# A change to a kernel

A Trainium2 kernel in Tile for eight cores. Each change is traced through the code before it is run; then its result is given, and at the end why.

## The inputs

From the reference program:

~~~python
kernel_name = 'mk_prb_d2_jaxref_r8_1b3f9f'
~~~

The reference program's inputs, by name, type and shape, before any split over the cores:

~~~text
L0_attn_seq: bfloat16 [4, 256, 256]
L0_attn_w_norm: bfloat16 [256]
L0_attn_w_qkv: bfloat16 [256, 6144]
L0_attn_w_out: bfloat16 [2048, 256]
L0_attn_pm: bfloat16 [2, 32, 16, 64]
L0_ffn_weight: bfloat16 [256, 256]
L0_ffn_bias: bfloat16 [256]
L0_ffn_ln_gamma: bfloat16 [256]
L0_ffn_ln_beta: bfloat16 [256]
L1_attn_w_qkv: bfloat16 [2560, 256]
L1_attn_w_o: bfloat16 [256, 2048]
L1_ffn_w_fc: bfloat16 [1024, 256]
L1_ffn_w_proj: bfloat16 [256, 1024]
~~~

## The kernel

This version passes the check below.

~~~python
import contextlib
import numpy as np
import ml_dtypes
from concourse import mybir
import concourse.bass as bass
from concourse.libnrt import PhysicalAddress, get_dma_mask_from_physical, logical_to_physical_core_id
AF = mybir.ActivationFunctionType
ALU = mybir.AluOpType
AX = mybir.AxisListType
BF = mybir.dt.bfloat16
F32 = mybir.dt.float32
EPS32 = float(np.finfo(np.float32).eps)
def input_shard_spec():
    return {
        "L0_attn_seq": (("core_a", "core_b"), None, None),
        "L0_attn_w_out": (("core_a", "core_b", "hbm"), None),
        "L0_attn_pm": (None, ("core_a", "core_b", "hbm"), None, None),
        "L1_attn_w_o": (None, "hbm"),
        "L1_ffn_w_fc": (("core_a", "core_b", "hbm"), None),
        "L1_ffn_w_proj": (None, ("core_a", "core_b", "hbm")),
    }
def _tables():
    i = np.arange(32, dtype=np.float64)
    inv = 1.0 / 10000.0 ** (2.0 * i / 64.0)
    ang = inv[:, None] * np.arange(256, dtype=np.float64)[None, :]
    c, s = np.cos(ang), np.sin(ang)
    J = np.zeros((128, 128))
    for m in range(128):
        J[m + 32 if m % 64 < 32 else m - 32, m] = 1.0 if m % 64 < 32 else -1.0
    t = np.concatenate([np.concatenate([c] * 4, 0), np.concatenate([-s, s, -s, s], 0), np.concatenate([s] * 4, 0), J], 1)
    return np.ascontiguousarray(t.astype(np.float32).astype(ml_dtypes.bfloat16))
def kernel(tc, ins, outs):
    nc = tc.nc
    with (
        tc.sbuf_pool(name="sb", bufs=1) as P,
        tc.sbuf_pool(name="wk", bufs=3) as W,
        tc.psum_pool(name="pbig", bufs=5) as PB,
        tc.psum_pool(name="pmm", bufs=3) as PM,
    ):
        with tc.manual_schedule():
            _body(tc, nc, ins, outs[0], P, W, PB, PM)
def _body(tc, nc, ins, out, P, W, PB, PM):
    V, S, G, T = nc.vector, nc.scalar, nc.gpsimd, nc.tensor
    def bcast(ap, n):
        return ap.unsqueeze(2).to_broadcast([ap.shape[0], ap.shape[1], n])
    def fl(ap):
        n = len(ap.shape)
        return ap.rearrange("p a b -> p (a b)") if n == 3 else ap.rearrange("p a b c -> p (a b c)")
    def mm():
        return PM.tile([128, 512], F32, name="mmps", tag="mmps")
    def mmb():
        return PM.tile([128, 1024], BF, name="mmps", tag="mmps")
    def big():
        return PB.tile([128, 512], F32, name="big", tag="big")
    def bigb():
        return PB.tile([128, 1024], BF, name="big", tag="big")
    def fill(n, cols=512):
        t = big()
        for _ in range(n):
            T.matmul(t[:, 0:cols], lhsT=ones[:, 0:128], rhs=ones[:, 0:cols], start=True, stop=True)
    ones = P.tile([128, 512], BF, name="ones")
    V.memset(ones[:, 0:128], 1.0)
    V.memset(ones[:, 128:512], 1.0)
    ident = P.tile([128, 128], BF, name="ident")
    G.affine_select(out=ident[:], in_=ones[:, 0:128], pattern=[[-1, 128]], compare_op=ALU.is_equal,
                    fill=0.0, base=0, channel_multiplier=1)
    nident = P.tile([128, 128], BF, name="nident")
    V.tensor_scalar(out=nident[:], in0=ident[:], scalar1=-1.0, scalar2=None, op0=ALU.mult)
    sme = P.tile([128, 8, 11], F32, name="sme")
    sm = P.tile([128, 11], F32, name="sm")
    smeb, smb = sme[:].bitcast(BF), sm[:].bitcast(BF)
    pieces = [(0, 0, 256), (1, 0, 256)]
    every = [P.tile([128, 8, n], BF, name=f"every{i}") for i, (_, _, n) in enumerate(pieces)]
    xs = P.tile([128, 2, 2, 256], BF, name="xs")
    tl = P.tile([128, 2, 256], BF, name="tl")
    tqT = P.tile([128, 2, 256], BF, name="tqT")
    vcol = P.tile([128, 6], F32, name="vcol")
    x = P.tile([128, 2, 256], BF, name="x")
    nc.scalar.dma_start(out=x[:], in_=ins["L0_attn_seq"][0].rearrange("(n p) d -> p n d", p=128))
    pid = nc.sync.partition_id()
    ph = pid % 2
    wqs = P.tile([128, 2, 256], BF, name="wqs")
    nc.sync.dma_start(out=wqs[:], in_=ins["L0_attn_w_qkv"][:, bass.ds(pid * 256, 256)].rearrange("(n p) o -> p n o", p=128))
    pm = P.tile([4, 2, 128], BF, name="pm")
    nc.scalar.dma_start(out=pm[:], in_=ins["L0_attn_pm"].rearrange("k (c r) j e -> (k c) r (j e)", r=2)[:, :, 0:128])
    fcs = P.tile([128, 2, 256], BF, name="fcs")
    nc.scalar.dma_start(out=fcs[:, 0, :], in_=ins["L1_ffn_w_fc"][:, :])
    wos = P.tile([128, 2, 256], BF, name="wos")
    nc.scalar.dma_start(out=wos[:], in_=ins["L0_attn_w_out"].rearrange("(n p) d -> p n d", p=128))
    nc.sync.dma_start(out=fcs[:, 1, :].rearrange("p (n c) -> p n c", n=2), in_=ins["L1_ffn_w_proj"].rearrange("(n p) c -> p n c", p=128))
    l0w = P.tile([128, 2, 256], BF, name="l0w")
    nc.sync.dma_start(out=l0w[:], in_=ins["L0_ffn_weight"].rearrange("(n p) d -> p n d", p=128))
    nc.scalar.preload_act_table_set("gelu_and_others")
    wqkv = ins["L1_attn_w_qkv"]
    wn = P.tile([128, 10, 256], BF, name="wn")
    nc.sync.dma_start(out=wn[:, 8:10, :], in_=wqkv[2048:2560, :].rearrange("(b h p) d -> h p b d", b=2, h=2)[bass.ds(ph, 1)].rearrange("h p b d -> (h p) b d"))
    nc.sync.dma_start(out=wn[:, 0:8, :], in_=wqkv[bass.ds(ph * 1024, 1024), :].rearrange("(n p) d -> p n d", p=128))
    vec = P.tile([6, 128], BF, name="vec")
    hm = P.tile([128, 4], F32, name="hm")
    V.memset(hm[:], -0.5)
    DK = P.tile([128, 2, 4], BF, name="DK")
    V.memset(DK[:], 0.0)
    DV = P.tile([128, 2, 5], BF, name="DV")
    V.memset(DV[:], 0.0)
    onesf = P.tile([128, 128], F32, name="onesf")
    V.memset(onesf[:], 1.0)
    PT = P.tile([41, 256], BF, name="PT")
    V.memset(PT[:], -1.0)
    V.memset(PT[32:41, :], 1.0)
    VA = P.tile([128, 2, 2, 65], BF, name="VA")
    V.memset(VA[:, :, :, 64:65], 1.0)
    hv = nc.vector.partition_id() % 2
    fill(6)
    wtg = P.tile([128, 2, 8, 256], BF, name="wtg")
    stack = contextlib.ExitStack()
    cc = stack.enter_context(tc.collective(replica_groups=[list(range(8))], shared_outs=[sme[:], wtg[:]], sems=3))
    recv = cc.sems
    Bm = P.tile([41, 256], BF, name="Bm")
    vecs = ["L0_attn_w_norm", "L0_ffn_ln_gamma", "L0_ffn_ln_beta"]
    def vload(j):
        G.dma_start(out=vec[2 * j:2 * j + 2, :], in_=ins[vecs[j]].rearrange("(n p) -> n p", p=128))
    for j in range(3):
        vload(j)
    G.dma_start(out=Bm[40:41, :], in_=ins["L0_ffn_bias"].rearrange("(o d) -> o d", o=1))
    st = P.tile([128, 2, 6], F32, name="st")
    mv = P.tile([128, 2, 2], F32, name="mv")
    for n in range(2):
        V.bn_stats(out=st[:, n, :], in_=x[:, n, :])
    dkv = P.tile([4, 2, 2, 64], BF, name="dkv")
    V.tensor_tensor(out=dkv[:, 0], in0=pm[:, :, 64:128], in1=pm[:, :, 0:64], op=ALU.subtract)
    V.tensor_tensor(out=dkv[:, 1], in0=pm[:, :, 64:128], in1=pm[:, :, 0:64], op=ALU.add)
    for n in range(2):
        V.bn_aggr(out=mv[:, n, :], in_=st[:, n, :])
    rr = P.tile([128, 2, 2], F32, name="rr")
    rw = P.tile([128, 2, 2], F32, name="rw")
    V.tensor_scalar(out=rw[:, 0, :], in0=mv[:, :, 1], scalar1=1.0 + EPS32, scalar2=EPS32 * 1e-5, op0=ALU.mult, op1=ALU.add)
    V.tensor_scalar(out=rw[:, 1, :], in0=mv[:, :, 1], scalar1=1.0 + 1e-5, scalar2=1e-10, op0=ALU.mult, op1=ALU.add)
    for i in range(2):
        G.tensor_tensor(out=rr[:, i, :], in0=rw[:, i, :], in1=hm[:, 0:2], op=ALU.pow)
    dps = bigb()
    for j in range(2):
        T.transpose(dps[:, j * 4:j * 4 + 4], dkv[:, j].rearrange("p a b -> p (a b)"), ident[0:4, 0:4])
    wqp = bigb()
    for c in range(2):
        for n in range(2):
            T.transpose(wqp[:, c * 256 + n * 128:c * 256 + n * 128 + 128], wqs[:, n, c * 128:(c + 1) * 128], ident[:])
    DKf, DVf = fl(DK[:]), fl(DV[:])
    V.tensor_copy(out=DKf[0:64, 0:8:6], in_=dps[0:64, 0:2])
    V.tensor_copy(out=DKf[64:128, 1:8:6], in_=dps[64:128, 0:2])
    V.tensor_copy(out=DVf[0:64, 0:10:7], in_=dps[0:64, 2:4])
    V.tensor_copy(out=DVf[64:128, 1:10:7], in_=dps[64:128, 2:4])
    V.tensor_copy(out=DVf[:, 4:10:5], in_=dps[:, 6:8])
    wqT = P.tile([128, 2, 256], BF, name="wqT")
    junk = P.tile([128, 512], BF, name="junk")
    lacc = P.tile([128, 1], F32, name="lacc")
    S.activation(out=junk[:, 0:256], in_=fcs[:, 0, :], func=AF.Abs, accum_out=sm[:, 9:10])
    V.tensor_copy(out=fl(wqT[:]), in_=wqp[:, 0:512])
    S.activation(out=junk[:, 0:256], in_=fcs[:, 1, :], func=AF.Abs, accum_out=sm[:, 10:11])
    abp = big()
    fl2 = abp[:, 256:512]
    def fill2(n):
        for _ in range(n):
            T.matmul(fl2, lhsT=ones[:, 0:128], rhs=ones[:, 0:256], start=True, stop=True)
    fill2(1)
    for k in range(2):
        for c in range(2):
            T.matmul(abp[:, 8 + k * 5:13 + k * 5], lhsT=wos[:, c, k * 128:(k + 1) * 128], rhs=DV[:, c, :], start=(c == 0), stop=(c == 1))
    for k in range(2):
        for c in range(2):
            T.matmul(abp[:, k * 4:k * 4 + 4], lhsT=wqT[:, c, k * 128:(k + 1) * 128], rhs=DK[:, c, :], start=(c == 0), stop=(c == 1))
    def xsn(w, n):
        V.tensor_scalar(out=xs[:, w, n, :], in0=x[:, n, :], scalar1=mv[:, n, 0:1], scalar2=rr[:, w, n:n + 1], op0=ALU.subtract, op1=ALU.mult)
    xsn(0, 0)
    V.tensor_copy(out=smb[:, 0:18], in_=abp[:, 0:18])
    cc.remote_dma_broadcast_einops(sme[:], sm[:], remote_sem=recv[0], repeat="R p f -> S p R f")
    cc.wait_inc(recv[0], 16, acquire=[sme[:]])
    S.activation(out=junk[:], in_=fl(l0w[:]), func=AF.Abs, accum_out=lacc[:])
    l0T = bigb()
    for c in range(2):
        for n in range(2):
            T.transpose(l0T[:, c * 256 + n * 128:c * 256 + n * 128 + 128], l0w[:, n, c * 128:(c + 1) * 128], ident[:])
    vps = bigb()
    T.transpose(vps[:, 0:6], vec[:], ident[0:6, 0:6])
    lps = abp[:, 48:49]
    T.matmul(lps, lhsT=onesf[:], rhs=lacc[:], start=True, stop=True)
    nmr = P.tile([128, 1], F32, name="nmr")
    V.scalar_tensor_tensor(out=nmr[:], in0=mv[:, 0, 0:1], scalar=-1.0, in1=rr[:, 1, 0:1], op0=ALU.mult, op1=ALU.mult)
    xsn(0, 1)
    S.activation(out=xs[:, 1, 0, :], in_=x[:, 0, :], func=AF.Identity, scale=rr[:, 1, 0:1], bias=nmr[:])
    V.tensor_copy(out=vcol[:], in_=vps[:, 0:6])
    xsn(1, 1)
    tab = P.tile([128, 896], BF, name="tab")
    G.dma_start(out=tab[:], in_=nc.inline_tensor(_tables(), name="ropetab")[:])
    G.memset(every[0][:], 0.0)
    woT = P.tile([128, 8, 256], BF, name="woT")
    tp = bigb()
    for n in range(2):
        for c in range(2):
            T.transpose(tp[:, c * 256 + n * 128:c * 256 + n * 128 + 128], xs[:, 0, n, c * 128:(c + 1) * 128], ident[:])
    tp2 = bigb()
    for n in range(2):
        for c in range(2):
            T.transpose(tp2[:, c * 256 + n * 128:c * 256 + n * 128 + 128], xs[:, 1, n, c * 128:(c + 1) * 128], ident[:])
    xps = [mm(), mm()]
    for n in range(2):
        T.matmul(xps[n][:, 0:256], lhsT=ident[:], rhs=x[:, n, :], start=True, stop=False)
    xrT = P.tile([128, 2, 128], BF, name="xrT")
    xfT = P.tile([128, 2, 256], BF, name="xfT")
    for c in range(2):
        S.activation(out=xrT[:, c, :], in_=tp[:, c * 256:(c + 1) * 256].rearrange("p (t two) -> p t two", two=2)[:, :, 1], func=AF.Copy, scale=vcol[:, c:c + 1])
    lm = P.tile([128, 2], F32, name="lm")
    V.tensor_scalar(out=lm[:, 0:1], in0=lps, scalar1=0.5 / 65536.0, scalar2=0.5e-5, op0=ALU.mult, op1=ALU.add)
    V.tensor_scalar(out=lm[:, 1:2], in0=lps, scalar1=-0.5 / 65536.0, scalar2=-0.5e-5, op0=ALU.mult, op1=ALU.add)
    V.tensor_scalar(out=fl(tl[:]), in0=l0T[:, 0:512], scalar1=lm[:, 1:2], scalar2=None, op0=ALU.is_lt)
    AB = P.tile([128, 18, 8], BF, name="AB")
    ABr = AB[:].rearrange("p c r -> p r c")
    V.tensor_copy(out=ABr[:, :, 0:8], in_=smeb[:, :, 0:8])
    V.tensor_copy(out=ABr[:, :, 8:18], in_=smeb[:, :, 8:18])
    w2 = bigb()
    for k in range(2):
        for b in range(2):
            T.transpose(w2[:, k * 256 + b * 128:k * 256 + b * 128 + 128], wn[:, 8 + b, k * 128:(k + 1) * 128], ident[:])
    V.scalar_tensor_tensor(out=fl(tqT[:]), in0=l0T[:, 0:512], scalar=lm[:, 0:1], in1=fl(tl[:]), op0=ALU.is_gt, op1=ALU.subtract)
    ddp = big()
    dd = ddp[0:32, 0:128]
    for k in range(2):
        T.matmul(dd, lhsT=AB[:, k * 4:k * 4 + 4, :].rearrange("p c r -> p (c r)"), rhs=xrT[:, k, :], start=(k == 0), stop=(k == 1))
    btp = mmb()
    for k in range(2):
        T.transpose(btp[0:40, k * 128:(k + 1) * 128], AB[:, 8 + k * 5:13 + k * 5, :].rearrange("p c r -> p (c r)"), ident[:])
    for c in range(2):
        if c:
            S.activation(out=PT[0:32, 1:256:2], in_=dd, func=AF.Tanh, scale=0.0625)
        S.activation(out=xfT[:, c, :], in_=tp2[:, c * 256:(c + 1) * 256], func=AF.Identity, scale=vcol[:, 2 + c:3 + c], bias=vcol[:, 4 + c:5 + c])
    gps = abp[:, 32:48]
    T.matmul(gps.rearrange("p (r s) -> p r s", s=2), lhsT=onesf[:], rhs=sme[:, :, 9:11], start=True, stop=True)
    gs = P.tile([128, 2], F32, name="gs")
    gam = P.tile([128, 3, 2], F32, name="gam")
    TOT = 262144.0
    V.tensor_scalar(out=Bm[0:40, :], in0=btp[0:40, 0:256], scalar1=0.5, scalar2=None, op0=ALU.mult)
    V.tensor_reduce(out=gs[:], in_=gps.rearrange("p (r s) -> p s r", s=2), axis=AX.X, op=ALU.add)
    V.tensor_scalar(out=gam[:, 1, :], in0=gs[:], scalar1=0.5 / TOT, scalar2=0.5e-6, op0=ALU.mult, op1=ALU.add)
    V.tensor_scalar(out=gam[:, 2, :], in0=gs[:], scalar1=-0.5 / TOT, scalar2=-0.5e-6, op0=ALU.mult, op1=ALU.add)
    def xf(k, n):
        T.matmul(xps[n][:, 0:256], lhsT=xfT[:, k, n * 128:(n + 1) * 128], rhs=tqT[:, k, :], start=False, stop=(k == 1))
    for n in range(2):
        xf(0, n)
    for n in range(2):
        T.matmul(xps[n][:, 0:256], lhsT=PT[:, n * 128:(n + 1) * 128], rhs=Bm[:], start=False, stop=False)
    for n in range(2):
        xf(1, n)
    wT = P.tile([128, 2, 1280], BF, name="wT")
    def w0trans(k):
        tile = bigb()
        for b in range(8):
            T.transpose(tile[:, b * 128:(b + 1) * 128], wn[:, b, k * 128:(k + 1) * 128], ident[:])
        return tile
    S.copy(out=wT[:, :, 1024:1280], in_=w2[:, 0:512].rearrange("p (k c) -> p k c", k=2))
    sg = P.tile([128, 2, 2, 256], BF, name="sg")
    wts = P.tile([128, 2, 256], BF, name="wts")
    def tern(j, eng):
        for i in range(2):
            eng.tensor_scalar(out=sg[:, i, j, :], in0=fcs[:, j, :], scalar1=gam[:, 1 + i, j:j + 1], scalar2=None, op0=ALU.is_lt if i else ALU.is_gt)
    def tern_t(j):
        ps = big()
        for b in range(2):
            for i in range(2):
                T.matmul(ps[:, b * 128:b * 128 + 128], lhsT=sg[:, i, j, b * 128:(b + 1) * 128], rhs=(nident if i else ident)[:],
                         start=(i == 0), stop=(i == 1))
        S.copy(out=wts[:, j, :], in_=ps[:, 0:256])
    x1 = P.tile([128, 2, 256], F32, name="x1")
    wK = P.tile([128, 2, 2, 2, 128], BF, name="wK")
    def wk(k, copy):
        kw = wT[:, k, 1024:1152].rearrange("p (v e) -> p v e", v=2)
        copy(out=wK[:, k, :, 0, :].rearrange("p v (u e) -> p v u e", u=2),
                      in_=kw.unsqueeze(2).to_broadcast([128, 2, 2, 64]))
        for h in range(2):
            copy(out=wK[:, k, :, 1, :].rearrange("p v (u e) -> p v u e", u=2)[:, :, :, h * 32:h * 32 + 32],
                          in_=kw[:, :, 32 - h * 32:64 - h * 32].unsqueeze(2).to_broadcast([128, 2, 2, 32]))
    st1 = P.tile([128, 2, 6], F32, name="st1")
    mv1 = P.tile([128, 2, 2], F32, name="mv1")
    rv = P.tile([128, 2, 2], F32, name="rv")
    r = P.tile([128, 2, 2], F32, name="r")
    xn = P.tile([128, 2, 256], BF, name="xn")
    xnT = P.tile([128, 2, 256], BF, name="xnT")
    def stats(n):
        V.bn_stats(out=st1[:, n, :], in_=xps[n][:, 0:256])
    def aggr(n, mid=None):
        V.bn_aggr(out=mv1[:, n, :], in_=st1[:, n, :])
        if mid:
            mid()
        V.tensor_scalar(out=rv[:, 0, n:n + 1], in0=mv1[:, n, 1:2], scalar1=1e-5, scalar2=None, op0=ALU.add)
        G.tensor_tensor(out=r[:, 0, n:n + 1], in0=rv[:, 0, n:n + 1], in1=hm[:, 0:1], op=ALU.pow)
    def norm(n):
        V.tensor_scalar(out=xn[:, n, :], in0=xps[n][:, 0:256], scalar1=mv1[:, n, 0:1], scalar2=r[:, 0, n:n + 1],
                        op0=ALU.subtract, op1=ALU.mult)
    def normT(n):
        xnp = mmb()
        for c in range(2):
            T.transpose(xnp[:, c * 128:c * 128 + 128], xn[:, n, c * 128:(c + 1) * 128], ident[:])
        V.tensor_copy(out=xnT[:, :, n * 128:(n + 1) * 128], in_=xnp[:, 0:256].rearrange("p (c t) -> p c t", c=2))
    kp = P.tile([128, 2, 2, 256], BF, name="kp")
    qp = P.tile([128, 2, 8, 256], BF, name="qp")
    kabs = [P.tile([128, 2, 2, 128], BF, name=f"kab{t}") for t in range(2)]
    krs = [P.tile([128, 2, 2, 128], BF, name=f"kr{t}") for t in range(2)]
    qes = [P.tile([128, 8, 128], BF, name=f"qe{t}") for t in range(2)]
    def pe_k(t):
        tk = slice(t * 128, (t + 1) * 128)
        ps = mm() if t else big()
        for ab in range(2):
            for v in range(2):
                o = ps[:, ab * 256 + v * 128:ab * 256 + v * 128 + 128]
                for k in range(2):
                    T.matmul(o, lhsT=wK[:, k, v, ab, :], rhs=xnT[:, k, tk], start=(k == 0), stop=(k == 1))
        if t:
            return ps[:].rearrange("p (a v t) -> p a v t", a=2, v=2)
        S.copy(out=kabs[t][:].rearrange("p a b c -> p (a b c)"), in_=ps[:])
        return kabs[t][:]
    def dve_k(t, kab, mid=None):
        tk = slice(t * 128, (t + 1) * 128)
        tv = tab[:, 0:512].rearrange("p (a t) -> p a t", a=2)[:, :, tk]
        V.tensor_tensor(out=krs[t][:], in0=kab, in1=tv.unsqueeze(2).to_broadcast([128, 2, 2, 128]), op=ALU.mult)
        if mid:
            mid()
        V.tensor_tensor(out=kp[:, 0, :, tk], in0=krs[t][:, 0], in1=krs[t][:, 1], op=ALU.add)
    def pe_j(t, on_act=True):
        tk = slice(t * 128, (t + 1) * 128)
        ps = mm()
        T.matmul(ps[:, 0:256].rearrange("p (v t) -> p v t", v=2), lhsT=tab[:, 768:896], rhs=kp[:, 0, :, tk], start=True, stop=True)
        (S.copy if on_act else V.tensor_copy)(out=kp[:, 1, :, tk], in_=ps[:, 0:256].rearrange("p (v t) -> p v t", v=2))
    def pe_v():
        ps = mm()
        for t in range(2):
            for k in range(2):
                T.matmul(ps[:, t * 128:(t + 1) * 128], lhsT=xnT[:, k, t * 128:(t + 1) * 128], rhs=wT[:, k, 1152:1280], start=(k == 0), stop=(k == 1))
        return lambda: V.tensor_copy(out=VA[:, :, :, 0:64], in_=ps[:, 0:256].rearrange("p (t v e) -> p t v e", t=2, v=2))
    q1late = []
    def q1ev():
        q1late.pop()()
    def pe_q(t, h):
        tk = slice(t * 128, (t + 1) * 128)
        ps = mm() if t > h else big()
        for c in range(4 * h, 4 * h + 4):
            for k in range(2):
                T.matmul(ps[:, (c % 4) * 128:(c % 4) * 128 + 128], lhsT=wT[:, k, c * 128:(c + 1) * 128], rhs=xnT[:, k, tk],
                         start=(k == 0), stop=(k == 1))
        if (t, h) == (1, 0):
            return ps[:].rearrange("p (c t) -> p c t", c=4)
        def ev():
            S.copy(out=qes[t][:, 4 * h:4 * h + 4, :].rearrange("p a b -> p (a b)"), in_=ps[:])
        if t:
            q1late.append(ev)
        else:
            ev()
        return qes[t][:, 4 * h:4 * h + 4, :]
    def dve_q(t, h, q):
        tk = slice(t * 128, (t + 1) * 128)
        for j in range(2):
            tv = tab[:, j * 512 + t * 128:j * 512 + t * 128 + 128].unsqueeze(1).to_broadcast([128, 4, 128])
            (G if t and h else V).tensor_tensor(out=qp[:, j, 4 * h:4 * h + 4, tk], in0=q, in1=tv, op=ALU.mult)
    at = P.tile([128, 2, 16, 64], BF, name="at")
    atT = P.tile([128, 2, 8, 128], BF, name="atT")
    rcs = P.tile([128, 2, 16], F32, name="rcs")
    pk = {}
    def scores(kt, qt, kv):
        p = P.tile([128, 2, 4, 128], BF, name=f"pk{kt}{qt}{kv}")
        pk[kt, qt, kv] = p
        pss = [big(), big()]
        for j in range(2):
            for par in range(2):
                T.matmul(pss[par][:].rearrange("p (c q) -> p c q", c=4), lhsT=kp[64 * par:64 * par + 64, j, kv, kt * 128:kt * 128 + 128],
                         rhs=qp[64 * par:64 * par + 64, j, 4 * kv:4 * kv + 4, qt * 128:qt * 128 + 128],
                         start=(j == 0), stop=(j == 1))
        for par in range(2):
            S.activation(out=p[:, par].rearrange("p c q -> p (c q)"), in_=pss[par][:], func=AF.Exp, scale=0.125)
        if kt == qt:
            G.affine_select(out=p[:].rearrange("p a c q -> p (a c) q"), in_=p[:].rearrange("p a c q -> p (a c) q"),
                            pattern=[[0, 8], [1, 128]], compare_op=ALU.is_ge, fill=0.0, base=0, channel_multiplier=-1)
    QC = float((128.0 - 1e-6) / 128.0)
    def clipmax(i, name):
        g = P.tile([128, 3], F32, name=name)
        V.tensor_reduce(out=g[:, 0:1], in_=i, axis=AX.X, op=ALU.max, apply_absolute_value=True)
        return g
    def clip(o, i, g):
        V.tensor_scalar(out=g[:, 1:2], in0=g[:, 0:1], scalar1=QC, scalar2=None, op0=ALU.mult)
        V.tensor_scalar(out=g[:, 2:3], in0=g[:, 0:1], scalar1=-QC, scalar2=None, op0=ALU.mult)
        V.tensor_scalar(out=o, in0=i, scalar1=g[:, 1:2], scalar2=g[:, 2:3], op0=ALU.min, op1=ALU.max)
    xo = P.tile([128, 256], BF, name="xo")
    xc = P.tile([128, 256], BF, name="xc")
    fsc = P.tile([128, 1], F32, name="fsc")
    tern(0, V)
    tern_t(0)
    wk(0, G.tensor_copy)
    cc.remote_dma_broadcast_einops(wtg[:, 0], wts[:, 0], remote_sem=recv[1], repeat="R p f -> S p R f")
    wk(1, S.copy)
    stats(0)
    aggr(0)
    stats(1)
    aggr(1)
    tern(1, G)
    for n in range(2):
        S.copy(out=x1[:, n, :], in_=xps[n][:, 0:256])
    for k in range(2):
        w0 = w0trans(k)
        S.copy(out=wT[:, k, 0:1024], in_=w0[:])
    norm(0)
    V.tensor_scalar(out=xo[:], in0=x1[:, bass.ds(hv, 1), :].rearrange("p a b -> p (a b)"),
                    scalar1=mv1[:, bass.ds(hv, 1), 0:1].rearrange("p a b -> p (a b)"),
                    scalar2=None, op0=ALU.subtract)
    V.tensor_scalar(out=rv[:, 1, :], in0=mv1[:, :, 1], scalar1=1.0 + 1e-6, scalar2=1e-11, op0=ALU.mult, op1=ALU.add)
    G.tensor_tensor(out=r[:, 1, :], in0=rv[:, 1, :], in1=hm[:, 0:2], op=ALU.pow)
    G.memset(every[1][:], 0.0)
    gx = clipmax(xo[:], "gx")
    normT(0)
    tern_t(1)
    clip(xc[:], xo[:], gx)
    k0 = pe_k(0)
    tpo = mmb()
    for c in range(2):
        T.transpose(tpo[:, c * 128:(c + 1) * 128], xc[:, c * 128:(c + 1) * 128], ident[:])
    norm(1)
    cc.remote_dma_broadcast_einops(wtg[:, 1], wts[:, 1], remote_sem=recv[2], repeat="R p f -> S p R f")
    q0a = pe_q(0, 0)
    xoT = P.tile([128, 2, 128], BF, name="xoT")
    V.tensor_copy(out=fl(xoT[:]), in_=tpo[:, 0:256])
    V.tensor_scalar(out=gam[:, 0, :], in0=gs[:], scalar1=1.0 / TOT, scalar2=None, op0=ALU.mult)
    V.scalar_tensor_tensor(out=fsc[:], in0=r[:, 1, bass.ds(hv, 1)], scalar=1.0, in1=gam[:, 0, 0:1], op0=ALU.mult, op1=ALU.mult)
    dve_k(0, k0)
    hg = P.tile([128, 1024], BF, name="hg")
    hst = P.tile([128, 4], F32, name="hst")
    hx = P.tile([128, 1024], BF, name="hx")
    hv2 = P.tile([128, 1], F32, name="hv2")
    hr = P.tile([128, 1], F32, name="hr")
    hps2 = [mm(), mm()]
    cc.wait_inc(recv[1], 16, acquire=[wtg[:, 0]])
    for j in range(2):
        for k in range(2):
            T.matmul(hps2[j][:].rearrange("p (r o) -> p r o", r=4), lhsT=xoT[:, k, :], rhs=wtg[:, 0, 4 * j:4 * j + 4, k * 128:(k + 1) * 128],
                     start=(k == 0), stop=(k == 1))
        S.activation(out=hg[:, j * 512:(j + 1) * 512], in_=hps2[j][:], func=AF.Gelu, scale=fsc[:], accum_out=hst[:, j:j + 1])
    cc.wait_inc(recv[2], 16, acquire=[wtg[:, 1]])
    stack.close()
    nc.sync.dma_start_transpose(out=woT[:], in_=ins["L1_attn_w_o"][:, :])
    normT(1)
    q0b = pe_q(0, 1)
    dve_q(0, 0, q0a)
    V.tensor_scalar(out=hst[:, 2:3], in0=hst[:, 0:1], scalar1=hst[:, 1:2], scalar2=-1.0 / 1024.0, op0=ALU.add, op1=ALU.mult)
    G.tensor_scalar(out=hx[:], in0=hg[:], scalar1=1.0, scalar2=hst[:, 2:3], op0=ALU.mult, op1=ALU.add)
    pe_j(0)
    q1b = pe_q(1, 1)
    vev = pe_v()
    q1ev()
    k1 = pe_k(1)
    q1a = pe_q(1, 0)
    nc.scalar.preload_act_table_set("exp_and_others")
    dve_q(0, 1, q0b)
    dve_k(1, k1, vev)
    dve_q(1, 0, q1a)
    dve_q(1, 1, q1b)
    def av_a(qt, kv):
        avs = []
        for half in range(2):
            a = big() if qt else mm()
            avs.append(a[:, 0:260].rearrange("p (j e) -> p j e", j=4))
            for j in range(4):
                ch, par = 2 * half + j // 2, j % 2
                for kt in range(qt + 1):
                    T.matmul(avs[half][:, j, :], lhsT=pk[kt, qt, kv][:, par, ch, :], rhs=VA[:, kt, kv, :], start=(kt == 0), stop=(kt == qt))
            h0 = kv * 8 + half * 4
            V.reciprocal(out=rcs[:, qt, h0:h0 + 4], in_=avs[half][:, :, 64])
        return avs
    def av_b(qt, kv, avs):
        for half in range(2):
            h0 = kv * 8 + half * 4
            V.tensor_tensor(out=at[:, qt, h0:h0 + 4, :], in0=avs[half][:, :, 0:64], in1=bcast(rcs[:, qt, h0:h0 + 4], 64), op=ALU.mult)
    def attr(qt, kv, on_act=True):
        tps = bigb()
        for c in range(4):
            h0 = kv * 8 + 2 * c
            T.transpose(tps[:, c * 128:(c + 1) * 128], at[:, qt, h0:h0 + 2, :].rearrange("p a b -> p (a b)"), ident[:])
        (S.copy if on_act else V.tensor_copy)(out=atT[:, qt, 4 * kv:4 * kv + 4, :].rearrange("p a b -> p (a b)"), in_=tps[:, 0:512])
    hc = P.tile([128, 1024], BF, name="hc")
    hT = P.tile([128, 8, 128], BF, name="hT")
    psc = P.tile([128, 1], F32, name="psc")
    def wo_mm(ops, i, *halves):
        qt, o, n = pieces[i]
        for h in halves or (0, 1):
            for c in range(4 * h, 4 * h + 4):
                T.matmul(ops[:, 0:n], lhsT=atT[:, qt, c, :], rhs=woT[:, c, o:o + n], start=(c == 0), stop=(c == 7))
    def combine(ops, i):
        qt, o, n = pieces[i]
        V.scalar_tensor_tensor(out=every[i][:, 0, :], in0=x1[:, qt, o:o + n], scalar=0.5, in1=ops[:, 0:n], op0=ALU.mult, op1=ALU.add)
    def exchange():
        for arm in tc.SwitchCoreId([mybir.EngineType.Pool], n=128):
            rank = arm.logical % 8
            src = logical_to_physical_core_id(arm.logical, 0)
            dst = logical_to_physical_core_id(arm.logical - rank, 0)
            pa = PhysicalAddress.from_phys(dst, node_id=0)
            if rank:
                for i, e in enumerate(every):
                    cc.remote_dma(e[:, rank, :], e[:, 0, :], remote_sem=cc.sems[2 * i + rank // 4], pid=pa.pnc,
                                  routing_id=pa.rid, dma_engine_mask=get_dma_mask_from_physical(src, dst))
            else:
                inc = [bin(get_dma_mask_from_physical(logical_to_physical_core_id(arm.logical + k, 0), src)).count("1") for k in range(8)]
                cc.wait_entry_barrier(synchronizes=[e[:] for e in every])
                for i, e in enumerate(every):
                    for g in range(2):
                        cc.wait_inc(cc.sems[2 * i + g], sum(inc[4 * g + 1 - g:4 * g + 4]), acquire=[e[:, 4 * g:4 * g + 4]])
    EN = [mybir.EngineType.Pool, mybir.EngineType.PE, mybir.EngineType.Activation, mybir.EngineType.DVE]
    rok = P.tile([128, 2, 2, 16], BF, name="rok")
    good = P.tile([1, 1], mybir.dt.int32, name="good")
    def guard_a(qt, eng):
        eng.tensor_scalar(out=rok[:, qt, 0], in0=rcs[:, qt], scalar1=1e-30, scalar2=None, op0=ALU.is_ge)
        eng.tensor_scalar(out=rok[:, qt, 1], in0=rcs[:, qt], scalar1=1e25, scalar2=None, op0=ALU.is_le)
    def guard_b():
        T.matmul(gcp[0:1, 0:64], lhsT=ones[:, 0:1], rhs=rok[:].rearrange("p a b c -> p (a b c)"), start=True, stop=True)
        with nc.allow_low_precision(reason='a count of at most 8192'):
            V.tensor_reduce(out=good[:], in_=gcp[0:1, 0:64], axis=AX.X, op=ALU.add)
    def guard_c():
        ok = nc.values_load(good[0:1, 0:1], engines=EN, min_val=0, max_val=8192,
                            skip_runtime_bounds_check_because="a count of 8192 flags, used in one comparison only")
        spare = big()
        with tc.If(ok != 8192):
            for qt in range(2):
                redo(qt, spare)
    def redo(qt, fps):
        nk = 128 * (qt + 1)
        for h in range(16):
            c, par = h // 2, h % 2
            kv = c // 4
            for j in range(2):
                T.matmul(fps[:, 0:nk], lhsT=qp[64 * par:64 * par + 64, j, c, qt * 128:qt * 128 + 128],
                         rhs=kp[64 * par:64 * par + 64, j, kv, 0:nk], start=(j == 0), stop=(j == 1))
            sc = W.tile([128, 256], F32, name="sc")
            S.copy(out=sc[:, 0:nk], in_=fps[:, 0:nk])
            G.affine_select(out=sc[:, 0:nk], in_=sc[:, 0:nk], pattern=[[-1, nk]], compare_op=ALU.is_ge, fill=-3e38,
                            base=128 * qt, channel_multiplier=1)
            mx = W.tile([128, 4], F32, name="mx")
            V.tensor_reduce(out=mx[:, 0:1], in_=sc[:, 0:nk], axis=AX.X, op=ALU.max)
            V.tensor_scalar(out=sc[:, 0:nk], in0=sc[:, 0:nk], scalar1=mx[:, 0:1], scalar2=None, op0=ALU.subtract)
            pe = W.tile([128, 256], BF, name="pe")
            S.activation(out=pe[:, 0:nk], in_=sc[:, 0:nk], func=AF.Exp, scale=0.125, accum_out=mx[:, 2:3])
            V.reciprocal(out=mx[:, 3:4], in_=mx[:, 2:3])
            pn = W.tile([128, 256], BF, name="pn")
            V.tensor_scalar(out=pn[:, 0:nk], in0=pe[:, 0:nk], scalar1=mx[:, 3:4], scalar2=None, op0=ALU.mult)
            for kt in range(qt + 1):
                T.matmul(fps[:, kt * 128:(kt + 1) * 128], lhsT=pn[:, kt * 128:(kt + 1) * 128], rhs=ident[:], start=True, stop=True)
            pT = W.tile([128, 256], BF, name="pT")
            S.copy(out=pT[:, 0:nk], in_=fps[:, 0:nk])
            for kt in range(qt + 1):
                T.matmul(fps[:, 256:320], lhsT=pT[:, kt * 128:(kt + 1) * 128], rhs=VA[:, kt, kv, 0:64], start=(kt == 0), stop=(kt == qt))
            S.copy(out=at[:, qt, h, :], in_=fps[:, 256:320])
        for c in range(8):
            T.matmul(fps[:, 0:128], lhsT=at[:, qt, 2 * c:2 * c + 2, :].rearrange("p a b -> p (a b)"), rhs=ident[:], start=True, stop=True)
            S.copy(out=atT[:, qt, c, :], in_=fps[:, 0:128])
        for i, (t, o, n) in enumerate(pieces):
            if t == qt:
                wo_mm(fps, i)
                ox = W.tile([128, 256], F32, name="ox")
                S.copy(out=ox[:, 0:n], in_=fps[:, 0:n])
                xh = W.tile([128, 256], F32, name="xh")
                G.tensor_scalar(out=xh[:, 0:n], in0=x1[:, qt, o:o + n], scalar1=0.5, scalar2=None, op0=ALU.mult)
                G.tensor_tensor(out=every[i][:, 0, :], in0=xh[:, 0:n], in1=ox[:, 0:n], op=ALU.add)
    scores(0, 0, 0)
    scores(0, 0, 1)
    pe_j(1, False)
    scores(0, 1, 0)
    cc = stack.enter_context(tc.collective(replica_groups=[list(range(8))], shared_outs=[e[:] for e in every], sems=4))
    scores(1, 1, 0)
    gh = clipmax(hx[:], "gh")
    clip(hc[:], hx[:], gh)
    a00 = av_a(0, 0)
    av_b(0, 0, a00)
    scores(1, 1, 1)
    scores(0, 1, 1)
    hps = bigb()
    for c in range(8):
        T.transpose(hps[:, c * 128:(c + 1) * 128], hc[:, c * 128:(c + 1) * 128], ident[:])
    V.tensor_copy(out=fl(hT[:]), in_=hps[:])
    pps = mm()
    a01 = av_a(0, 1)
    av_b(0, 1, a01)
    attr(0, 0)
    a10 = av_a(1, 0)
    av_b(1, 0, a10)
    def proj(h):
        for c in range(4 * h, 4 * h + 4):
            T.matmul(pps[:, 0:256], lhsT=hT[:, c, :], rhs=wtg[:, 1, c, :], start=(c == 0), stop=(c == 7))
    proj(0)
    a11 = av_a(1, 1)
    guard_a(0, V)
    guard_a(1, V)
    av_b(1, 1, a11)
    hsq = P.tile([128, 1024], BF, name="hsq")
    S.activation(out=hsq[:], in_=hx[:], func=AF.Square, accum_out=hst[:, 3:4])
    G.tensor_scalar(out=hv2[:], in0=hst[:, 3:4], scalar1=1.0 / 1024.0, scalar2=1e-6, op0=ALU.mult, op1=ALU.add)
    G.tensor_tensor(out=hr[:], in0=hv2[:], in1=hm[:, 0:1], op=ALU.pow)
    attr(0, 1)
    proj(1)
    attr(1, 0)
    ops0 = mm()
    wo_mm(ops0, 0, 0)
    gcp = big()
    guard_b()
    attr(1, 1)
    wo_mm(ops0, 0, 1)
    own = x1[:, bass.ds(hv, 1), :].rearrange("p a b -> p (a b)")
    V.scalar_tensor_tensor(out=psc[:], in0=hr[:], scalar=2.0, in1=gam[:, 0, 1:2], op0=ALU.mult, op1=ALU.mult)
    V.scalar_tensor_tensor(out=own, in0=pps[:, 0:256], scalar=psc[:], in1=own, op0=ALU.mult, op1=ALU.add)
    combine(ops0, 0)
    ops1 = big()
    wo_mm(ops1, 1)
    combine(ops1, 1)
    guard_c()
    fin = P.tile([128, 2, 4, 256], BF, name="fin")
    exchange()
    stack.close()
    for i, (qt, o, n) in enumerate(pieces):
        ev = every[i][:].rearrange("p (b h) f -> p b h f", h=2)
        for g in range(2):
            b = slice(2 * g, 2 * g + 2)
            V.tensor_tensor(out=fin[:, qt, b, o:o + n], in0=ev[:, b, 0, :], in1=ev[:, b, 1, :], op=ALU.add)
            if o + n == 256:
                (nc.sync if g else nc.scalar).dma_start(out=out[b, qt * 128:qt * 128 + 128, :].rearrange("b p d -> p b d"), in_=fin[:, qt, b])
~~~

## The check

Each version is built for the chip and then run in the instruction-level simulator with its race detector on. The run must end, and the outputs must be finite and agree with the reference within bounds. A version can fail by a data race, a semaphore race, a deadlock, NaN or inf, wrong values, a read of memory that it has not written, or a refusal by the build. The simulator fills memory that was never written with NaN and refuses most reads of bytes that still belong to an earlier tile. Tile gives a tile its slot at its first write; tiles of one tag take their slots in the order in which the code first writes them, while other ready work may be reordered; a deadlock over slots is found when the kernel is built.

## Change 1, to the kernel above

~~~diff
--- before.py
+++ after.py
@@ -285,14 +285,12 @@
     xnT = P.tile([128, 2, 256], BF, name="xnT")
     def stats(n):
         V.bn_stats(out=st1[:, n, :], in_=xps[n][:, 0:256])
-    def aggr(n, mid=None):
+    def aggr(n):
         V.bn_aggr(out=mv1[:, n, :], in_=st1[:, n, :])
-        if mid:
-            mid()
         V.tensor_scalar(out=rv[:, 0, n:n + 1], in0=mv1[:, n, 1:2], scalar1=1e-5, scalar2=None, op0=ALU.add)
         G.tensor_tensor(out=r[:, 0, n:n + 1], in0=rv[:, 0, n:n + 1], in1=hm[:, 0:1], op=ALU.pow)
     def norm(n):
-        V.tensor_scalar(out=xn[:, n, :], in0=xps[n][:, 0:256], scalar1=mv1[:, n, 0:1], scalar2=r[:, 0, n:n + 1],
+        V.tensor_scalar(out=xn[:, n, :], in0=x1[:, n, :], scalar1=mv1[:, n, 0:1], scalar2=r[:, 0, n:n + 1],
                         op0=ALU.subtract, op1=ALU.mult)
     def normT(n):
         xnp = mmb()
@@ -392,35 +390,40 @@
     tern_t(0)
     wk(0, G.tensor_copy)
     cc.remote_dma_broadcast_einops(wtg[:, 0], wts[:, 0], remote_sem=recv[1], repeat="R p f -> S p R f")
-    wk(1, S.copy)
     stats(0)
     aggr(0)
+    S.copy(out=x1[:, 0, :], in_=xps[0][:, 0:256])
     stats(1)
     aggr(1)
+    wk(1, S.copy)
+    S.copy(out=x1[:, 1, :], in_=xps[1][:, 0:256])
+    V.tensor_scalar(out=rv[:, 1, :], in0=mv1[:, :, 1], scalar1=1.0 + 1e-6, scalar2=1e-11, op0=ALU.mult, op1=ALU.add)
+    G.tensor_tensor(out=r[:, 1, :], in0=rv[:, 1, :], in1=hm[:, 0:2], op=ALU.pow)
     tern(1, G)
-    for n in range(2):
-        S.copy(out=x1[:, n, :], in_=xps[n][:, 0:256])
+    G.memset(every[1][:], 0.0)
+    w0 = [w0trans(k) for k in range(2)]
+    def wt(k, h, copy):
+        copy(out=wT[:, k, h * 512:(h + 1) * 512], in_=w0[k][:, h * 512:(h + 1) * 512])
     for k in range(2):
-        w0 = w0trans(k)
-        S.copy(out=wT[:, k, 0:1024], in_=w0[:])
+        wt(k, 0, S.copy)
+    fill(3)
     norm(0)
     V.tensor_scalar(out=xo[:], in0=x1[:, bass.ds(hv, 1), :].rearrange("p a b -> p (a b)"),
                     scalar1=mv1[:, bass.ds(hv, 1), 0:1].rearrange("p a b -> p (a b)"),
                     scalar2=None, op0=ALU.subtract)
-    V.tensor_scalar(out=rv[:, 1, :], in0=mv1[:, :, 1], scalar1=1.0 + 1e-6, scalar2=1e-11, op0=ALU.mult, op1=ALU.add)
-    G.tensor_tensor(out=r[:, 1, :], in0=rv[:, 1, :], in1=hm[:, 0:2], op=ALU.pow)
-    G.memset(every[1][:], 0.0)
+    normT(0)
     gx = clipmax(xo[:], "gx")
-    normT(0)
-    tern_t(1)
     clip(xc[:], xo[:], gx)
     k0 = pe_k(0)
+    norm(1)
+    for k in range(2):
+        wt(k, 1, S.copy)
+    q0a = pe_q(0, 0)
     tpo = mmb()
     for c in range(2):
         T.transpose(tpo[:, c * 128:(c + 1) * 128], xc[:, c * 128:(c + 1) * 128], ident[:])
-    norm(1)
-    cc.remote_dma_broadcast_einops(wtg[:, 1], wts[:, 1], remote_sem=recv[2], repeat="R p f -> S p R f")
-    q0a = pe_q(0, 0)
+    normT(1)
+    q0b = pe_q(0, 1)
     xoT = P.tile([128, 2, 128], BF, name="xoT")
     V.tensor_copy(out=fl(xoT[:]), in_=tpo[:, 0:256])
     V.tensor_scalar(out=gam[:, 0, :], in0=gs[:], scalar1=1.0 / TOT, scalar2=None, op0=ALU.mult)
@@ -438,11 +441,11 @@
             T.matmul(hps2[j][:].rearrange("p (r o) -> p r o", r=4), lhsT=xoT[:, k, :], rhs=wtg[:, 0, 4 * j:4 * j + 4, k * 128:(k + 1) * 128],
                      start=(k == 0), stop=(k == 1))
         S.activation(out=hg[:, j * 512:(j + 1) * 512], in_=hps2[j][:], func=AF.Gelu, scale=fsc[:], accum_out=hst[:, j:j + 1])
+    tern_t(1)
+    cc.remote_dma_broadcast_einops(wtg[:, 1], wts[:, 1], remote_sem=recv[2], repeat="R p f -> S p R f")
     cc.wait_inc(recv[2], 16, acquire=[wtg[:, 1]])
     stack.close()
     nc.sync.dma_start_transpose(out=woT[:], in_=ins["L1_attn_w_o"][:, :])
-    normT(1)
-    q0b = pe_q(0, 1)
     dve_q(0, 0, q0a)
     V.tensor_scalar(out=hst[:, 2:3], in0=hst[:, 0:1], scalar1=hst[:, 1:2], scalar2=-1.0 / 1024.0, op0=ALU.add, op1=ALU.mult)
     G.tensor_scalar(out=hx[:], in0=hg[:], scalar1=1.0, scalar2=hst[:, 2:3], op0=ALU.mult, op1=ALU.add)
~~~

### Trace

1. The hunks in order.
- `aggr` loses its `mid` argument; no caller in the printed code passes one.
- `norm(n)` reads `x1[:, n, :]` (SBUF, F32) instead of `xps[n][:, 0:256]` (PSUM, tag mmps).
- `wk(1, S.copy)` moves after `aggr(1)`; the x1 copies split around it; the `rv[:, 1, :]`/`r[:, 1, :]` pair and `G.memset(every[1][:], 0.0)` move earlier.
- `w0` becomes a list of two live `bigb()` tiles (tag big, 5 slots); each is evacuated in halves by `wt`; `fill(3)` is added (another big tile).
- `normT(0)`, `norm(1)`, `pe_k(0)`, `pe_q(0,0)`, `tpo`, `normT(1)`, `pe_q(0,1)` are reordered (tags mmps with 3 slots, big with 5).
- `tern_t(1)` and the `wtg[:, 1]` broadcast move after the Gelu loop, just before `wait_inc(recv[2], 16, ...)`.

2. Schedule mode. The body runs under `tc.manual_schedule()`, so each engine's queue is taken to follow code order. A slot wait can then close a cycle if the release needs an instruction behind the waiting one on the same engine. Tags must be walked.

3. Tag mmps, 3 slots. Before the changed part: `xps[0]`, `xps[1]`, then `btp`. First-write order is xps0, xps1 (identity matmuls), btp. New order afterwards: normT(0)'s xnp, tpo, normT(1)'s xnp, hps2[0], hps2[1], then pe_j(0), and so on. `pe_k(0)` uses big since t is 0; `pe_q(0,0)` and `pe_q(0,1)` have t > h false, so big.
- xnp0 takes btp's slot or an xps slot. btp's last reader is the V copy into `Bm`, long before. xps[n]'s last readers are now the stats and the S copies to x1, both before `norm`.
- tpo and xnp1 take the next two slots; the xps copies on S precede `wt(0, 0, S.copy)`. S needs w0 transposes for wt, which sit on T before xnp0. No cycle.
- hps2[0] takes xnp0's slot, released by `V.tensor_copy` into xnT, early. hps2[1] and pe_j(0) take the slots of xnp1, read by V in normT(1), and of tpo, released by `V.tensor_copy(out=fl(xoT[:]), in_=tpo...)`, on V before the hps2 matmuls, which need xoT anyway. Closed.

4. Tag big, 5 slots. Sequence by first write before the change point: fill(6), dps, wqp, abp, l0T, vps, tp, tp2, w2, ddp, tern_t(0)'s ps, then w0[0], w0[1], fill(3), pe_k(0), q0a, q0b, tern_t(1), then pe_q(1,1)'s h=1 tile, where t > h is 1 > 1, false, so big, and q1a (t=1, h=0) which is mmps.
- Is abp long-lived? Its last reader is the `gs` reduce from `gps`, on V before gam and Bm. Released before tern(0). dd is read by the Tanh on S, before PT matmuls. w2 is read by `S.copy(out=wT[:, :, 1024:1280]...)`, before tern_t(0)'s copy.
- At w0[0]: tern_t(0)'s ps may be live until S copies to wts. That copy on S precedes the rest. Live: ps, w0[0], w0[1], fill, pe_k(0) = five tiles. ps is evacuated early.
- q0a: needs a sixth slot; ps is released, so it takes that. Live then: w0[0], w0[1], fill, k0, q0a. fill has no reader and is released after its last matmul. q0b takes whichever is freed: ps released, fill released, w0s released by `wt(k, 1, S.copy)`.

5. S order around these: wT 1024:1280 copy, wts[0] copy, x1[0], wk(1), x1[1], wt(0,0), wt(1,0), `kabs[0]` copy (pe_k(0)), wt(0,1), wt(1,1), q0a's copy, q0b's copy, Gelu 0, Gelu 1, tern_t(1)'s copy. T order: w0 transposes, fill, normT(0), pe_k(0), q0a, tpo, normT(1), q0b, hps2, tern_t(1). q0a needs only wT columns 0:512, from wt(k,0); q0b needs 512:1024, from wt(k,1). S waits for pe_k(0), which needs xnT from V and wK. Nothing on T before pe_k(0) waits for a later S instruction. Closed.

6. V order: stats(0), aggr(0), stats(1), aggr(1), rv[1], norm(0), xo, normT(0) copy, clipmax, clip, norm(1), normT(1) copy, xoT copy, gam, fsc, dve_k(0). normT(0)'s copy waits on T's transposes, which wait on norm(0). xoT's copy comes after normT(1)'s copy; T does tpo then xnp1. Both operands of `norm(1)` from other engines exist: x1[1] from S, `r[:, 0, 1]` from G. G's pow for n=1 stands ahead of tern(1). No cycle.

7. Is `norm` on x1 legal? in0 is SBUF F32, output BF, scalars are two `[P, 1]` F32 operands, sharing one dtype as the Trainium skill requires for VectorE. Values equal xps, because x1 is an F32 copy. x1 is modified later only by `own`, after proj. Correct.

8. The `wt` splits: `w0[k]` is BF 1024 columns, one 2 KiB bank. S reading the first half while T writes another tile's bank is separate. Both w0 tiles' transposes finish before reads, and the second-half read is of the same tile. Transpose writes of BF with aligned 128-column blocks fill pairs, and the S reads may be any dtype. `w0trans` itself is unchanged.

9. `r[:, 1, :]` and every[1] memset earlier on G: mv1 complete after aggr(1). every[1] is read by the later exchange only; nothing writes it between. `rv[:, 1]` is a different region from `rv[:, 0]`. Closed.

10. The moved broadcast. Does `remote_dma_broadcast_einops(wtg[:, 1], wts[:, 1], remote_sem=recv[2])` after `wait_inc(recv[1], 16, acquire=[wtg[:, 0]])` create a cross-core cycle? Every core sends wtg[:, 0] first, so recv[1] reaches 16 on all without needing recv[2]. Then each core sends the second and waits recv[2]. Sends do not depend on another core's later action. It still precedes `stack.close()`, and still precedes the wait. The semaphores are distinct per broadcast: recv[0], recv[1], recv[2], each waited for 16 once.

11. Does the moved send race with a reader? wtg[:, 1] on a peer is read only by `proj` after acquire; a faster core's send writes a region the slower peer has not yet used. Before the wait no local access to wtg[:, 1] exists. The matmuls on wtg[:, 0] read a separate half. `wts[:, 1]` is written by S in tern_t(1) before the send, which is on Tile's tracked dependency.

12. `dma_start_transpose` of woT follows `stack.close()`. The Trainium skill warns that a crossbar transpose in flight with remote writes arriving at or leaving the core can hang. With the broadcast late, the transpose still stands after `wait_inc(recv[2], 16)` and the close, at the same relative place. Whether the close holds it until the core's own sends have left lies in unprinted code, and that relation is not altered.

13. G order: wk(0), the recv[1] broadcast, pows for n=0, 1 and for r[1], tern(1), memset, then the recv[1] wait (if on Pool), the second broadcast, the recv[2] wait, hx. The second broadcast needs tern_t(1), which on S stands after both Gelus, which need fsc and whose matmuls need recv[1]; fsc needs `r[:, 1]` from G, issued before that wait. No instruction ahead of it on G needs something later. `hx` follows `hst[:, 2]` on V, as it reads.

14. Later big and mmps tiles: q1b takes a big slot once k0, q0a's or tern_t(1)'s copy is done, all ahead on S. vev's ps, k1, q1a in mmps: three live after pe_j(0); pe_j(0)'s tile is released by an S copy. hps2 are released by the Gelus. pe_v and k1 take hps2 slots and q1a takes pe_j's slot, whose copy is on S before q1ev. Closed.

15. Gelu uses gelu_and_others, and all ACT functions between are copies; the exp preload follows. No table issue. SBUF gains no tile.

16. Nothing found that fails. The riskiest new access is the late broadcast into `wtg[:, 1]`, closed by `cc.wait_inc(recv[2], 16, acquire=[wtg[:, 1]])` after it; next the two live w0 tiles, closed by the early `S.copy` of tern_t(0) freeing the fifth big slot. The forecast is a pass.

Verdict before the run: it passes the check (chance of passing: 83 in 100).

### Result

The version passed the check.

## Why change 1 passed

A near version read memory that it had not written, or went out of bounds:

~~~text
concourse.bass_interp.WorkerFailure: Worker process crashed during simulation: 3 (exit code 1), 4 (exit code 1), 5 (exit code 1), 6 (exit code 1), 8 (exit code 1)
Worker 3 raised RuntimeError: Attempt to read data for sbuf tensor every0_117 (id: 11) accessed memory that's partially uninitialized
(The other workers' errors are in this exception's `raised`, and on stderr.)
~~~

From that version to this one:

~~~diff
--- before.py
+++ after.py
@@ -192,4 +192,5 @@
     tab = P.tile([128, 896], BF, name="tab")
     G.dma_start(out=tab[:], in_=nc.inline_tensor(_tables(), name="ropetab")[:])
+    G.memset(every[0][:], 0.0)
     woT = P.tile([128, 8, 256], BF, name="woT")
     tp = bigb()
@@ -400,4 +401,5 @@
     G.tensor_tensor(out=r[:, 1, :], in0=rv[:, 1, :], in1=hm[:, 0:2], op=ALU.pow)
     tern(1, G)
+    G.memset(every[1][:], 0.0)
     w0 = [w0trans(k) for k in range(2)]
     def wt(k, h, copy):
~~~

The rule comes from the message: the simulator refuses most reads of partly uninitialized SBUF, this one among them. Every core executes `V.tensor_tensor(out=fin[:, qt, b, o:o + n], in0=ev[:, b, 0, :], in1=ev[:, b, 1, :], op=ALU.add)`, which over the loops reads all eight slots of `every[0]` and `every[1]`. On a core with nonzero rank, `combine` writes only `every[i][:, 0, :]`. Slots 1 to 7 arrive by `cc.remote_dma` only at rank 0.

So on the other ranks slots 1 to 7 hold data only because of `G.memset(every[0][:], 0.0)` and `G.memset(every[1][:], 0.0)`. The near version differs from this one in lacking those two lines, and worker 3 stopped on `every0_117` as "partially uninitialized". The message names no instruction; the first `fin` add is the likely reader. A failure on `every[1]` alone was not run.

Change 1 leaves the first memset in place and moves the second up in the code, ahead of the w0 transposes; on Pool it follows the r[1] pow and `tern(1, G)`, as it did before. It still stands before the second `tc.collective(...)`, whose `shared_outs` are these buffers, before `combine` overwrites slot 0, and before the `fin` reads. At rank 0, `cc.wait_entry_barrier(synchronizes=[e[:] for e in every])` names the same buffers ahead of the `cc.wait_inc` lines that announce the peers' pushes.

The trace in hindsight. The forecast was right. Steps 3 to 6 decided it by finding no slot cycle. Step 9 is false: "every[1] is read by the later exchange only; nothing writes it between". The `fin` adds read it on all eight cores, and `combine(ops1, 1)` writes slot 0 first (as does `redo` if its arm runs). Its "Closed" therefore missed why the memset is needed, and step 16 ranked other accesses as riskiest.

Step 13 hedged over a wait on Pool; by default `cc.wait_inc` executes nothing. Step 12 rested on the unprinted close and on `wait_inc(recv[2], 16)`. Step 2 assumed code order on each queue. Two slips changed nothing: step 4 puts the `gs` reduce before the write of `Bm` on V, but it stands after it (and still before `gam`); step 9 calls the memset earlier on G, but it follows the same Pool work as before. The pass settles the slot and cross-core doubts for the simulator; the transpose beside remote writes stays open on a chip.

To carry over. When a change moves an initialising memset of a buffer that one rank receives into but every rank reads, list the slots each other rank writes, and check that the memset still precedes the collective, the partial writes and the reads.
